# A change to a kernel

A Trainium2 kernel in Tile. Each change is traced through the code before it is run; then its result is given, and at the end why.

## The inputs

From the reference program:

~~~python
kernel_name = 'mk_macaron_d2_jaxref_r8_daa5a9'
~~~

The reference program's inputs, by name, type and shape:

~~~text
L0_attn_q: float32 [16, 256, 128]
L0_attn_w_qs: float32 [128, 1024]
L0_attn_w_ks: float32 [128, 1024]
L0_attn_w_vs: float32 [128, 1024]
L0_attn_w_rel_pos_k: float32 [192, 1024]
L0_attn_rel_embed_bias: float32 [1, 8, 1, 128]
L0_attn_rel_pos_bias: float32 [1, 8, 1, 128]
L0_attn_w_out: float32 [1024, 128]
L0_attn_b_out: float32 [128]
L0_ffn_wqkv: float32 [2, 128, 1536]
L0_ffn_q_scale: float32 [2, 64]
L0_ffn_k_scale: float32 [2, 64]
L0_ffn_wo: float32 [2, 512, 128]
L0_ffn_ln_g: float32 [2, 128]
L0_ffn_ln_b: float32 [2, 128]
L0_ffn_w1: float32 [2, 128, 682]
L0_ffn_b1: float32 [2, 682]
L0_ffn_w2: float32 [2, 341, 128]
L0_ffn_b2: float32 [2, 128]
L1_attn_in_w: float32 [128, 512]
L1_attn_in_b: float32 [512]
L1_attn_conv_w: float32 [4, 1, 256]
L1_attn_conv_b: float32 [256]
L1_attn_A: float32 [256, 16]
L1_attn_Dp: float32 [256]
L1_attn_B_w: float32 [256, 16]
L1_attn_B_b: float32 [16]
L1_attn_C_w: float32 [256, 16]
L1_attn_C_b: float32 [16]
L1_attn_dt_w: float32 [256, 256]
L1_attn_dt_b: float32 [256]
L1_attn_out_w: float32 [256, 128]
L1_attn_out_b: float32 [128]
L1_ffn_centroids: float32 [64, 128]
L1_ffn_expert_biases: float32 [64]
L1_ffn_Ws_up: float32 [128, 64]
L1_ffn_Ws_down: float32 [64, 128]
L1_ffn_W_up: float32 [64, 128, 64]
L1_ffn_W_down: float32 [64, 64, 128]
~~~

## The kernel

This version passes the check below. Parts that the changes do not touch are left out, as marked.

~~~python
import math
from contextlib import ExitStack
import numpy as np
import concourse.bass as bass
import concourse.tile as tile
from concourse import mybir
from concourse._compat import with_exitstack
F32 = mybir.dt.float32
F32R = mybir.dt.float32r
BF16 = mybir.dt.bfloat16
AF = mybir.ActivationFunctionType
ALU = mybir.AluOpType
AX = mybir.AxisListType
PSUM = bass.MemoryType.PSUM
DRAM = bass.MemoryType.DRAM
P = 128
NB, L, D = 16, 256, 128
NTOK = NB * L
T = 512
NCH = NTOK // T
H = 8
DH = 64
INNER = 512
HID = 341
KB = [(0, 128), (128, 128), (256, 85)]
E_, F_ = 64, 64
NST = 16
DI = 256
class Urgent:
    ev = 0
    def __init__(self, tc, eng):
        self.tc, self.eng = tc, eng
    def __getattr__(self, name):
        f = getattr(self.eng, name)
        def call(*args, **kw):
            if self.ev and any(isinstance(a, bass.AP) and a.space == PSUM for a in args[1:]):
                with self.tc.high_priority(offset=self.ev):
                    return f(*args, **kw)
            return f(*args, **kw)
        return call
PF = dict(ps=(1, 1, 1, 3), EV=300, NM=3, order='mpa', HLE='G', H2E='S', QBS='S', pt='VS', ot='SS', T1B=3, PRB=3, PTB=3, SQB=1, GP=100, lag=4, KT='V', VC='S', WOF=True, W2F=True)
PA = dict(ps=(2, 1, 2, 1, 1, 1), EV=300, order='arp', VT='VS', PE='VS', PT='VS', QH='SS', KH='S', lag=3, QB=4, PIB=5, PRB=2, PTB=2, SSB=3, NRM='GG', OH='S')
@with_exitstack
def kernel_body(ctx: ExitStack, tc: tile.TileContext, A: dict, out: bass.AP,
                        stages=("f", "a", "f", "m", "s", "m")):
    nc = tc.nc
    V, S, G, PE = Urgent(tc, nc.vector), Urgent(tc, nc.scalar), nc.gpsimd, nc.tensor
    cpool = ctx.enter_context(tc.tile_pool(name="const", bufs=1))
    psum = [None]
    lnp = ctx.enter_context(tc.tile_pool(name="ln", bufs=2))
    uid = [0]
    def nm(s):
        uid[0] += 1
        return f"{s}_{uid[0]}"
    def psum_tags(es, **bufs):
        psum[0] = (es.enter_context(tc.tile_pool(name=nm("psum"), bufs=1, space=PSUM)), bufs)
    def bank(tag="ps", n=1):
        pool, bufs = psum[0]
        return pool.tile([P, 512] if n == 1 else [P, n, 512], F32, tag=tag, name=nm(tag), bufs=bufs[tag])
    def xs(s):
        return xT[:, s // 2, (s % 2) * L:(s % 2 + 1) * L]
    def merge(*gens):
        gens = [[g, 0.0] for g in gens if g is not None]
        while gens:
            for e in list(gens):
                try:
                    next(e[0])
                except StopIteration:
                    gens.remove(e)
    def mm(o, a, b, start, stop):
        PE.matmul(o, a, b, start=start, stop=stop)
    def mm3(o, ah, al, bh, bl, start=True, stop=True):
        mm(o, ah, bh, start, False)
        mm(o, ah, bl, False, False)
        mm(o, al, bh, False, stop)
    def split(hi, lo, src, eng=None):
        e = eng or V
        e.tensor_copy(hi, src)
        e.tensor_tensor(lo, src, hi.bitcast(F32), ALU.subtract)
    def const(name, shape, src, dt=F32, eng=None):
        t = cpool.tile(shape, dt, tag=name, name=name)
        (eng or (nc.sync if dt == F32 else G)).dma_start(t, src)
        return t
    ident = const("ident", [P, P], A["c_ident"])
    identb = const("identb", [P, P], A["c_ident"], BF16)
    nhalf = cpool.tile([P, 16], F32, tag="nhalf", name="nhalf")
    G.memset(nhalf, -0.5)
    xT = cpool.tile([P, NCH, T], F32, tag="xT", name="xT")
    for c in range(NCH):
        nc.sync.dma_start(xT[:, c, :], A["xT"][:, c * T:(c + 1) * T])
    I32 = mybir.dt.int32
    def newton(x, pool):
        shp = list(x.shape)
        y = pool.tile(shp, F32, tag="nwy", name=nm("nwy"), bufs=2)
        t = pool.tile(shp, F32, tag="nwt", name=nm("nwt"), bufs=2)
        h = pool.tile(shp, F32, tag="nwh", name=nm("nwh"), bufs=2)
        V.tensor_scalar(t.bitcast(I32), x.bitcast(I32), 1, None, ALU.arith_shift_right)
        V.tensor_scalar(y.bitcast(I32), t.bitcast(I32), -1.0, float(0x5F3759DF), ALU.mult, ALU.add)
        V.tensor_scalar(h, x, -0.5, None, ALU.mult)
        for k in range(3):
            V.tensor_tensor(t, y, y, ALU.mult)
            V.tensor_tensor(t, t, h, ALU.mult)
            V.scalar_tensor_tensor(x if k == 2 else y, t, 1.5, y, ALU.add, ALU.mult)
    def rsqrt(dst, src, n):
        G.tensor_tensor(dst, src, nhalf[:, :n], ALU.pow)
    def ln_tok(tps, y):
        n, nt = len(tps), y.shape[1]
        w = P // n
        st = lnp.tile([P, nt, n, 6], F32, tag="st", name=nm("st"))
        mv = lnp.tile([P, nt, 2], F32, tag="mv", name=nm("mv"))
        ve = lnp.tile([P, nt], F32, tag="ve", name=nm("ve"))
        rs = lnp.tile([P, nt], F32, tag="rs", name=nm("rs"))
# ... lines 113 to 122 left out
    def ln_x(s, nt=2, tag="m"):
        tp = bank(tag)[:, :nt * P].rearrange("p (i d) -> p i d", i=nt)
        o = (s % 2) * L
        for i in range(nt):
            PE.transpose(tp[:, i, :], xT[:, s // 2, o + i * P:o + (i + 1) * P], ident)
        y = lnp.tile([P, nt, P], F32, tag="ytok", name=nm("ytok"))
        ln_tok([tp], y)
        yt = bank(tag)[:, :nt * P]
        for i in range(nt):
            PE.transpose(yt[:, i * P:(i + 1) * P], y[:, i, :], ident)
        return yt
    def hilo(pool, src, tag, n=T, bufs=None):
        hi = pool.tile([P, n], F32R, tag=tag + "h", name=nm(tag + "h"), bufs=bufs)
        lo = pool.tile([P, n], F32R, tag=tag + "l", name=nm(tag + "l"), bufs=bufs)
        S.copy(hi, src)
        V.tensor_tensor(lo, src, hi.bitcast(F32), ALU.subtract)
        return hi, lo
    def stage_ffn():
        with ExitStack() as es:
            Urgent.ev = PF["EV"]
            ps_ = PF["ps"]
            psum_tags(es, qk=1, tr=ps_[0], sc=ps_[1], tp=ps_[2], m=ps_[3])
            EN = dict(V=V, S=S, G=G)
            cp = lambda e: S.copy if e == "S" else EN[e].tensor_copy
            wp = es.enter_context(tc.tile_pool(name=nm("fw"), bufs=1))
            NQ, NY, NV, GR, W2F, WOF = 4, 2, 3, min(8, NB), PF['W2F'], PF['WOF']
            SQB, T1B, PRB, PTB = PF["SQB"], PF["T1B"], PF["PRB"], PF["PTB"]
            HLE, H2E, YG, NM = EN[PF["HLE"]], cp(PF["H2E"]), False, PF["NM"]
            wqh = wp.tile([P, 2, 1536], F32R, name="wqh")
            wql = wp.tile([P, 2, 1536], F32R, name="wql")
            if WOF:
                wof = wp.tile([P, 2, 4, P], F32, name="wof")
            else:
                woh = wp.tile([P, 2, 4, P], F32R, name="woh")
                wol = wp.tile([P, 2, 4, P], F32R, name="wol")
            w1h = wp.tile([P, 2, 2 * HID + 2], F32R, name="w1h")
            w1l = wp.tile([P, 2, 2 * HID + 2], F32R, name="w1l")
            if W2F:
                w2f = wp.tile([P, 2, 3, P], F32, name="w2f")
            else:
                w2h = wp.tile([P, 2, 3, P], F32R, name="w2h")
                w2l = wp.tile([P, 2, 3, P], F32R, name="w2l")
            b1e = wp.tile([P, 2, 6], F32, name="b1e")
            b2t = wp.tile([P, 2], F32, name="b2t")
            lgb = wp.tile([P, 2, 2], F32, name="lgb")
            ct = wp.tile([P, 2, 2, 2, DH], F32, name="ct")
            stb = wp.tile([P, 2, 2, 2, DH], F32, name="stb")
            masks = wp.tile([P, 2, 512], BF16, name="masks")
            qbd = [wp.tile([P, 4, 2, P], F32, name=f"qbd{i}") for i in range(NQ)]
            for t in qbd:
                G.memset(t, 0.0)
            h2s = [wp.tile([P, T], F32, name=f"h2s{i}") for i in range(2)]
            hhs = [(wp.tile([P, L], F32R, name=f"hh{i}"), wp.tile([P, L], F32R, name=f"hl{i}")) for i in range(2)]
            vss = [wp.tile([P, H, DH], F32, name=f"vs{i}") for i in range(2 * NV)]
# ... lines 177 to 181 left out
            for k in range(NV):
                G.memset(vss[2 * k][0:64], 0.0)
            stage = es.enter_context(ExitStack())
            wsp = stage.enter_context(tc.tile_pool(name=nm("fwst"), bufs=2))
            qsb = wsp.tile([P, 2, 2, DH], F32, tag="qsb", name=nm("qsb"), bufs=1)
            qsr = wsp.tile([P, 2, 2, DH], F32, tag="qsr", name=nm("qsr"), bufs=1)
# ... lines 188 to 195 left out
            cr = wsp.tile([P, 2, 2, 2, DH], F32, tag="cr", name=nm("cr"), bufs=1)
# ... lines 197 to 199 left out
            for l in range(2):
                for par in range(2):
                    V.tensor_tensor(ct[:, l, par, :, :], cr[:, 0, par, :, :], qsb[:, l, :, :], ALU.mult)
                    V.tensor_tensor(stb[:, l, par, :, :], cr[:, 1, par, :, :], qsr[:, l, :, :], ALU.mult)
            for l in range(2):
                w = wsp.tile([P, 1536], F32, tag="wst", name=nm("wst"))
                nc.sync.dma_start(w, A["wqkv"][l])
                split(wqh[:, l, :], wql[:, l, :], w)
                if WOF:
                    nc.sync.dma_start(wof[:, l], A["wo"][l].rearrange("(k p) d -> p k d", p=P))
                else:
                    w = wsp.tile([P, 1536], F32, tag="wst", name=nm("wst"))
# ... lines 212 to 214 left out
                w = wsp.tile([P, 1536], F32, tag="wst", name=nm("wst"))
                nc.sync.dma_start(w[:, :2 * HID], A["w1"][l])
                bp = bank("m")
                for j in range(6):
                    o, n = KB[j % 3]
                    o += HID * (j // 3)
                    mm(bp[:n, j:j + 1], w[:, o:o + n], lgb[:, l, 1:2], True, True)
                    V.tensor_tensor(b1e[:n, l, j:j + 1], bp[:n, j:j + 1], b1e[:n, l, j:j + 1], ALU.add)
                V.tensor_scalar(w[:, :2 * HID], w[:, :2 * HID], lgb[:, l, 0:1], None, ALU.mult)
                split(w1h[:, l, :2 * HID], w1l[:, l, :2 * HID], w[:, :2 * HID])
                if W2F:
                    for k, (o, n) in enumerate(KB):
                        nc.sync.dma_start(w2f[:n, l, k], A["w2"][l, o:o + n, :])
                    continue
                w = wsp.tile([P, 1536], F32, tag="wst", name=nm("wst"))
# ... lines 230 to 233 left out
            hp = es.enter_context(tc.tile_pool(name=nm("fh"), bufs=2))
            tp_ = es.enter_context(tc.tile_pool(name=nm("ft"), bufs=2))
            sp = es.enter_context(tc.tile_pool(name=nm("fs"), bufs=4))
            cnt = dict(q=0, z=0, h=0, v=0)
            def nxt(k, lst):
                t = lst[cnt[k] % len(lst)]
                cnt[k] += 1
                return t
            def project(l, s, st):
                if l == 0 and s % 2 == 0:
                    yt = ln_x(s, 4)
                    y = hp.tile([P, T], F32, tag="yT", name=nm("yT"), bufs=GR // 2 + 2)
# ... lines 246 to 251 left out
                for q in range(2):
                    pr_ = slice(64 * q, 64 * q + 64)
                    src, dh, dl = yT[pr_, :L - q], hh[pr_, q:], hl[pr_, q:]
                    S.copy(dh, src)
                    HLE.tensor_tensor(dl, src, dh.bitcast(F32), ALU.subtract)
                kT = tp_.tile([P, 4, L], F32, tag="kT", name=nm("kT"), bufs=2)
                yield
                vprev = None
                qbs, vts, tqs = [], [], []
                rr = sp.tile([P, 2, 2 * H], F32, tag="r", name=nm("r"), bufs=2)
                for par in range(2):
                    tok = slice(par * P, (par + 1) * P)
                    ps = bank("qk", 2)
                    for j in range(2):
# ... lines 266 to 268 left out
                    sq = tp_.tile([P, 2 * H, DH], F32, tag="sq", name=nm("sq"), bufs=SQB)
                    S.activation(sq, qk, AF.Square)
                    V.tensor_reduce(rr[:, par], sq, AX.X, ALU.add)
                    t1 = tp_.tile([P, 2, H, DH], F32, tag="t1", name=nm("t1"), bufs=T1B)
                    t2 = tp_.tile([P, 2, H, DH], F32, tag="t2", name=nm("t2"), bufs=1)
                    qk4 = ps.rearrange("p j (h d) -> p j h d", h=H)
                    V.tensor_tensor(t1, qk4, ct[:, l, par].unsqueeze(2).to_broadcast([P, 2, H, DH]), ALU.mult)
                    for q in range(2):
                        a, b = slice(32 * q, 32 * q + 32), slice(32 - 32 * q, 64 - 32 * q)
                        sb = stb[:, l, par, :, a].unsqueeze(2).to_broadcast([P, 2, H, 32])
                        V.tensor_tensor(t2[:, :, :, a], qk4[:, :, :, b], sb, ALU.mult)
                    t1 = t1.rearrange("p j h d -> p (j h) d")
# ... lines 281 to 286 left out
                    v = tp_.tile([P, H, DH], F32, tag="v", name=nm("v"), bufs=2 * NV)
                    cp(PF['VC'])(v, ps.rearrange("p (h d) -> p h d", h=H))
                    vs = nxt("v", vss)
                    nc.sync.dma_start(vs[64:128], v[0:64])
                    if par:
                        nc.sync.dma_start(vs[0:64], vprev[64:128])
                    vprev = v
# ... lines 294 to 297 left out
                newton(rf, sp)
                for par in range(2):
                    t1 = tqs[par]
                    G.tensor_tensor(t1, t1, rr[:, par].unsqueeze(2).to_broadcast([P, 2 * H, DH]), ALU.mult)
                    t1 = t1.rearrange("p h d -> p (h d)")
                    qb = nxt("q", qbd)
                    qbs.append(qb)
                    ps = bank("tr").rearrange("p (a w q) -> p a w q", a=4, w=2)
                    for a in range(4):
                        PE.transpose(ps[:, a], t1[:, a * P:(a + 1) * P], ident)
                    S.copy(qb[0:64, :, :, 0:64], ps[0:64])
                    cp(PF['QBS'])(qb[64:128, :, :, 64:128], ps[64:128])
                    yield
                    ps = bank("tr").rearrange("p (a q) -> p a q", a=4)
                    for a in range(4):
                        PE.transpose(ps[:, a], t1[:, 512 + a * P:512 + (a + 1) * P], ident)
                    cp(PF['KT'])(kT[:, :, par * P:(par + 1) * P], ps)
                    yield
                st["p"] = (qbs, kT, vts)
            def attend(l, s, st):
                qbs, kT, vts = st["p"]
                oh = hp.tile([P, 4, L], F32 if WOF else F32R, tag="oh", name=nm("oh"), bufs=3)
                ol = None if WOF else hp.tile([P, 4, L], F32R, tag="ol", name=nm("ol"), bufs=3)
                st["o"] = (oh, ol)
                for par in range(2):
                    tok = slice(par * P, (par + 1) * P)
                    pts = []
                    for wi in range(2):
# ... lines 326 to 335 left out
                        nm_ = sp.tile([P, 4], F32, tag="nm", name=nm("nm"))
                        sm = sp.tile([P, 4], F32, tag="sm", name=nm("sm"))
                        V.tensor_reduce(nm_, sc4, AX.X, ALU.max, negate=True)
                        pr = tp_.tile([P, 4, P], F32, tag="pr", name=nm("pr"), bufs=PRB)
# ... lines 340 to 348 left out
                        pt = tp_.tile([P, 4, P], F32, tag="pt", name=nm("pt"), bufs=PTB)
# ... lines 350 to 364 left out
            def mlp(l, s, sts):
                y1 = hp.tile([P, T], F32, tag="y1", name=nm("y1"), bufs=NY)
# ... lines 367 to 387 left out
                y = lnp.tile([P, 4, P], F32, tag="ytok", name=nm("ytok"))
# ... lines 389 to 395 left out
                g = hp.tile([P, 3, T], F32, tag="gelu", name=nm("gelu"))
# ... lines 397 to 408 left out
                acc = bank("m")
                if W2F:
                    for k3, (o, n) in enumerate(KB):
                        mm(acc, w2f[:n, l, k3, :], g[:n, k3], k3 == 0, k3 == 2)
                else:
                    gh = hp.tile([P, 3, T], F32R, tag="gh", name=nm("gh"))
                    gl = hp.tile([P, 3, T], F32R, tag="gl", name=nm("gl"))
# ... lines 416 to 419 left out
                yo = hp.tile([P, T], F32, tag="yT", name=nm("yT"), bufs=GR // 2 + 2)
# ... lines 421 to 426 left out
            def part(g, n):
                for _ in range(n):
                    if next(g, g) is g:
                        return
                    yield
            items = []
            for s0 in range(0, NB, GR):
                sts = [dict() for _ in range(GR)]
                for k in range(0, GR, 2):
                    sts[k]["pair"] = sts[k:k + 2]
                for l in range(2):
                    items += [(l, s0 + k, sts[k]) for k in range(GR)]
            n = len(items)
            m = None
            for k in range(n + PF["lag"]):
                j = k - PF["lag"]
                if j >= 0 and j % 2 == 0:
                    m = mlp(items[j][0], items[j][1], [items[j][2], items[j + 1][2]])
                    m1 = part(m, NM)
                elif j >= 0:
                    m1 = m
                gens = dict(m=m1 if j >= 0 else None,
                            a=attend(*items[k - 1]) if 0 <= k - 1 < n else None,
                            p=project(*items[k]) if k < n else None)
                merge(*(gens[o] for o in PF["order"]))
    def stage_attn():
        with ExitStack() as es:
            Urgent.ev = PA["EV"]
            psum_tags(es, **dict(zip(("qk", "pos", "con", "pT", "o", "acc"), PA["ps"])))
            EN = dict(V=V, S=S, G=G)
            cp = lambda e: S.copy if e == "S" else EN[e].tensor_copy
            wp = es.enter_context(tc.tile_pool(name=nm("aw"), bufs=1))
            dp = es.enter_context(tc.tile_pool(name=nm("ad"), bufs=6, space=DRAM))
            DM = H * P
            wh = {}
            sc = float(P) ** -0.5
            stage = es.enter_context(ExitStack())
            wsp = stage.enter_context(tc.tile_pool(name=nm("awst"), bufs=1))
            for n_ in ("qs", "ks", "vs"):
                wh[n_] = (wp.tile([P, DM], F32R, name=f"w{n_}h"), wp.tile([P, DM], F32R, name=f"w{n_}l"))
                w = wsp.tile([P, DM], F32, tag="wst", name=nm("wst"))
# ... lines 468 to 471 left out
            woh = wp.tile([P, H, P], F32R, name="waoh")
            wol = wp.tile([P, H, P], F32R, name="waol")
            w = wsp.tile([P, DM], F32, tag="wst", name=nm("wst"))
            nc.sync.dma_start(w.rearrange("p (h d) -> p h d", h=H), A["w_out"].rearrange("(h p) d -> p h d", p=P))
            split(woh, wol, w.rearrange("p (h d) -> p h d", h=H))
            bia = wp.tile([P, 2, H], F32, name="relb")
            nc.sync.dma_start(bia, A["relb"])
            bo = wp.tile([P, 1], F32, name="b_out")
            nc.sync.dma_start(bo, A["b_out"])
            rkh = wp.tile([P, H, 512], F32R, name="rkh")
            rkl = wp.tile([P, H, 512], F32R, name="rkl")
            pos = wsp.tile([P, 2, 512], F32, tag="pos", name="pos")
            nc.sync.dma_start(pos[:, 0, :], A["c_pos"][0:128, :])
            nc.sync.dma_start(pos[0:64, 1, :], A["c_pos"][128:192, :])
            wr = wsp.tile([P, 2, DM], F32, tag="wr", name="wr")
            nc.scalar.dma_start(wr[:, 0, :], A["w_rel"][0:128, :])
            nc.scalar.dma_start(wr[0:64, 1, :], A["w_rel"][128:192, :])
            for h in range(H):
                ps = bank("qk")
                hs = slice(h * P, (h + 1) * P)
                mm(ps, wr[:, 0, hs], pos[:, 0, :], True, False)
                mm(ps, wr[0:64, 1, hs], pos[0:64, 1, :], False, True)
                S.copy(rkh[:, h, :], ps)
                V.tensor_tensor(rkl[:, h, :], ps, rkh[:, h, :].bitcast(F32), ALU.subtract)
            stage.close()
            hp = es.enter_context(tc.tile_pool(name=nm("ah"), bufs=2))
            chunk = {}
            def project(c, h, st):
                if h == 0:
                    hh, hl = hilo(hp, ln_x(2 * c, 4, "qk"), "ay")
                    vt = hp.tile([P, 4, DM], F32, tag="av", name=nm("av"))
                    chunk[c] = dict(h=(hh, hl), v=vt)
                    yield
                    for i in range(4):
                        tok = slice(i * P, (i + 1) * P)
                        for j in range(2):
                            ps = bank("qk")
                            blk = slice(j * 512, (j + 1) * 512)
                            mm3(ps, hh[:, tok], hl[:, tok], wh["vs"][0][:, blk], wh["vs"][1][:, blk])
                            cp(PA['VT'][j])(vt[:, i, blk], ps)
                        yield
                hh, hl = chunk[c]["h"]
                hs = slice(h * P, (h + 1) * P)
                ps = bank("qk")
                mm3(ps, wh["qs"][0][:, hs], wh["qs"][1][:, hs], hh, hl)
                for j, nb in ((1, 2), (0, PA['QB'])):
                    qh = hp.tile([P, T], F32R, tag=f"q{j}h", name=nm("qh"), bufs=nb)
                    ql = hp.tile([P, T], F32R, tag=f"q{j}l", name=nm("ql"), bufs=nb)
                    if PA['QH'][j] == 'S':
                        S.activation(qh, ps, AF.Identity, bias=bia[:, j, h:h + 1])
                    else:
                        V.tensor_scalar(qh, ps, bia[:, j, h:h + 1], None, ALU.add)
                    V.scalar_tensor_tensor(ql, ps, bia[:, j, h:h + 1], qh.bitcast(F32), ALU.add, ALU.subtract)
                    st[j] = (qh, ql)
                yield
                ps = bank("qk")
                mm3(ps, wh["ks"][0][:, hs], wh["ks"][1][:, hs], hh, hl)
                st["k"] = hilo(hp, ps, "k", bufs=PA["QB"])
            def relpos(c, h, st):
                st["pi"] = []
                qh, ql = st[1]
                for s in range(2):
                    pe = hp.tile([P, 2, 384], F32, tag="pe", name=nm("pe"), bufs=2)
                    for t in range(2):
# ... lines 536 to 538 left out
                        mm3(ps[:, :384], qh[:, tok], ql[:, tok], rkh[:, h, r0:r0 + 384], rkl[:, h, r0:r0 + 384])
                        cp(PA['PE'][t])(pe[:, t, :], ps[:, :384])
                        yield
                    dr = dp.tile([2, P, 384], F32, tag="dr", name=nm("dr"))
                    nc.sync.dma_start(dr.rearrange("t p k -> p t k"), pe)
                    pi = hp.tile([P, 2, L], F32, tag="pi", name=nm("pi"), bufs=PA["PIB"])
# ... lines 545 to 548 left out
            def attend(c, h, st):
                hs = slice(h * P, (h + 1) * P)
                qh, ql = st[0]
                kh, kl = st["k"]
                vt = chunk[c]["v"]
                po = bank("o")
                for s in range(2):
# ... lines 556 to 558 left out
                    pr = hp.tile([P, 2, L], F32, tag="pr", name=nm("pr"), bufs=PA["PRB"])
                    sm = hp.tile([P, 2], F32, tag="sm", name=nm("sm"), bufs=4)
                    nmx = hp.tile([P, 2], F32, tag="nmx", name=nm("nmx"), bufs=4)
# ... lines 562 to 564 left out
                    for t in range(2):
                        ss = hp.tile([P, L], F32, tag="ss", name=nm("ss"), bufs=PA["SSB"])
                        V.tensor_tensor_reduce(ss, ps[:, t], pi[:, t, :], -1.0, 3.0e38, ALU.add, ALU.min, nmx[:, t:t + 1])
                        S.activation(pr[:, t], ss, AF.Exp, bias=nmx[:, t:t + 1], scale=-1.0, accum_out=sm[:, t:t + 1])
                    V.reciprocal(sm, sm)
                    for t in range(2):
                        EN[PA['NRM'][t]].tensor_scalar(pr[:, t], pr[:, t], sm[:, t:t + 1], 1.0, ALU.mult, ALU.mult)
                    yield
                    pt_ = bank("pT").rearrange("p (b q) -> p b q", b=2)
                    for t in range(2):
                        for b in range(2):
                            PE.transpose(pt_[:, b, t * P:(t + 1) * P], pr[:, t, b * P:(b + 1) * P], ident)
                    pt = hp.tile([P, 2, L], F32, tag="pt", name=nm("pt"), bufs=PA["PTB"])
                    cp(PA['PT'][s])(pt, pt_)
                    for b in range(2):
                        mm(po[:, seq], vt[:, 2 * s + b, hs], pt[:, b, :], b == 0, b == 1)
                    yield
                oh, ol = hilo(hp, po, "o")
# ... lines 583 to 586 left out
                if h == H - 1:
                    V.scalar_tensor_tensor(xT[:, c, :], acc, bo, xT[:, c, :], ALU.add, ALU.add)
            items = [(c, h, dict()) for c in range(NCH) for h in range(H)]
            n = len(items)
            for k in range(n + PA["lag"]):
                j = k - PA["lag"]
                gens = dict(a=attend(*items[j]) if 0 <= j < n else None,
                            r=relpos(*items[k - 1]) if 0 <= k - 1 < n else None,
                            p=project(*items[k]) if k < n else None)
                merge(*(gens[o] for o in PA["order"]))
    NP_ = E_ // 2
    CG = 2
    def moe_weights(wp):
        W = {}
        W["uph"] = wp.tile([P, NP_, P], F32R, name="uph")
        W["upl"] = wp.tile([P, NP_, P], F32R, name="upl")
        W["dn"] = wp.tile([P, NP_, P], F32, name="dn")
        for n_, shp in (("ce", [P, E_]), ("su", [P, F_])):
            W[n_ + "h"] = wp.tile(shp, F32R, name=n_ + "h")
            W[n_ + "l"] = wp.tile(shp, F32R, name=n_ + "l")
        W["sd"] = wp.tile([F_, D], F32, name="sd")
        W["eb"] = wp.tile([P, E_], F32, name="eb")
        return W
    def moe_load(W, st):
        for n_, shp in (("ce", [P, E_]), ("su", [P, F_])):
            w = st.tile([P, P], F32, tag="ws", name=nm("ws"))
# ... lines 613 to 617 left out
        for a0 in range(0, NP_, 8):
            a = slice(a0, a0 + 8)
            w = st.tile([P, 8, P], F32, tag="w", name=nm("w"))
            nc.sync.dma_start(w, A["w_up"].rearrange("k (a m) -> k a m", a=NP_)[:, a, :])
            split(W["uph"][:, a], W["upl"][:, a], w)
            nc.scalar.dma_start(W["dn"][:, a], A["w_down"].rearrange("(a p) d -> p a d", p=P)[:, a, :])
    def moe_pre(W, c, hp, dp, st):
        hh, hl = hilo(hp, ln_x(2 * c, 4, "pre"), "y")
        st["h"] = (hh, hl)
        yield
        af = bank("pre")[:, :4 * E_].rearrange("p (i e) -> p i e", i=4)
        for i in range(4):
            tok = slice(i * P, (i + 1) * P)
            mm3(af[:, i, :], hh[:, tok], hl[:, tok], W["ceh"], W["cel"])
        bi = hp.tile([P, 4, E_], F32, tag="bi", name=nm("bi"), bufs=1)
        V.tensor_tensor(bi, af, W["eb"].unsqueeze(1).to_broadcast([P, 4, E_]), ALU.add)
        sg = hp.tile([P, 4, E_], F32, tag="sg", name=nm("sg"), bufs=1)
        S.activation(sg, af, AF.Sigmoid)
        yield
        m8 = hp.tile([P, 4, 8], F32, tag="m8", name=nm("m8"), bufs=1)
        rp = hp.tile([P, 4, E_], F32, tag="rp", name=nm("rp"), bufs=1)
        for i in range(4):
            V.max(m8[:, i, :], bi[:, i, :])
            V.match_replace(rp[:, i, :], m8[:, i, :], bi[:, i, :], -3.0e38)
        V.tensor_tensor(rp, rp, bi, ALU.not_equal)
        G.tensor_tensor(sg, sg, rp, ALU.mult)
        sm = hp.tile([P, 4], F32, tag="gsm", name=nm("gsm"), bufs=1)
        V.tensor_reduce(sm, sg, AX.X, ALU.add)
        V.tensor_scalar(sm, sm, 1e-8, None, ALU.add)
        V.reciprocal(sm, sm)
        G.tensor_tensor(sg, sg, sm.unsqueeze(2).to_broadcast([P, 4, E_]), ALU.mult)
        yield
        ps = bank("pre")[:E_]
        for i in range(4):
            PE.transpose(ps[:, i * P:(i + 1) * P], sg[:, i, :], ident)
        cwT = hp.tile([E_, T], F32, tag="cwT", name=nm("cwT"), bufs=1)
        S.copy(cwT, ps)
        dr = dp.tile([E_, T], F32, tag="cw", name=nm("cwd"))
        nc.sync.dma_start(dr, cwT)
        st["cw"] = dr
    def moe_main(W, c, hp, st):
        hh, hl = st["h"]
        acc = bank("macc")
        cwb = None
        def down(a, g, kw):
            if a is None:
                mm(acc, W["sd"], g, True, False)
            else:
                mm(acc, W["dn"][:, a, :], g, False, a == NP_ - 1)
        ps = bank("up")
        mm3(ps[:F_], W["suh"], W["sul"], hh, hl)
        g = hp.tile([F_, T], F32, tag="shg", name=nm("shg"), bufs=1)
        S.activation(g, ps[:F_], AF.Silu)
        pend = [(None, g)]
        for a in range(NP_):
            if a % CG == 0:
                cwb = hp.tile([P, CG, T], F32, tag="cwb", name=nm("cwb"), bufs=4)
                src = st["cw"][2 * a:2 * a + 2 * CG, :].rearrange("(k j) t -> j k t", j=2)
                for j in range(2):
                    nc.sync.dma_start(cwb[64 * j:64 * j + 64], src[j].partition_broadcast(F_))
            ps = bank("up")
            mm3(ps, W["uph"][:, a, :], W["upl"][:, a, :], hh, hl)
            g = hp.tile([P, T], F32, tag="mg", name=nm("mg"), bufs=4)
            S.activation(g, ps, AF.Silu)
            (G if a % 5 in (1, 3) else V).tensor_tensor(g, g, cwb[:, a % CG, :], ALU.mult)
            pend.append((a, g))
            if len(pend) > 2:
                down(*pend.pop(0), None)
            yield
        for p_ in pend:
            down(*p_, None)
        V.scalar_tensor_tensor(xT[:, c, :], acc, 0.5, xT[:, c, :], ALU.mult, ALU.add)
    NG = 4
    def ssm_weights(wp):
        W = {}
        for n_, shp in (("in", [1, 512]), ("dt", [2, DI]), ("ow", [2, D]), ("bc", [2, 64])):
            W[n_ + "h"] = wp.tile([P] + shp, F32R, name=n_ + "h")
            W[n_ + "l"] = wp.tile([P] + shp, F32R, name=n_ + "l")
        for n_, shp in (("in_b", [P, 4]), ("conv_w", [P, 2, 4]), ("conv_b", [P, 2]), ("Amat", [P, 2, NST]),
                        ("Dp", [P, 2]), ("dt_b", [P, 2]), ("out_b", [P, 1]), ("bc_b", [64, 1])):
            W[n_] = wp.tile(shp, F32, name="s_" + n_)
            nc.scalar.dma_start(W[n_], A[n_])
        W["bsel"] = wp.tile([64, 32], F32R, name="bsel")
        G.dma_start(W["bsel"], A["c_bsel"])
        W["xz"] = wp.tile([P, 2, 2, L + 3], F32, name="xz")
        G.memset(W["xz"], 0.0)
        W["dA"] = [wp.tile([P, 2, 2, L], F32, name=f"dA{i}") for i in range(NG + 2)]
        for t in W["dA"]:
            G.memset(t[:, :, :, 0:1], 0.0)
        W["n"] = 0
        return W
    def ssm_load(W, st):
        def load(n_, shp, src):
            w = st.tile([P, 512], F32, tag="w", name=nm("w"))
            v = w[:, :shp[0] * shp[1]].rearrange("p (a b) -> p a b", a=shp[0])
            for dst, s_ in src:
                nc.sync.dma_start(v[:, :, dst], s_)
            split(W[n_ + "h"], W[n_ + "l"], v)
        load("in", [1, 512], [(slice(0, 512), A["in_w"].unsqueeze(1))])
        load("dt", [2, DI], [(slice(0, DI), A["dt_w"].rearrange("(k p) m -> p k m", p=P))])
        load("ow", [2, D], [(slice(0, D), A["out_w"].rearrange("(k p) m -> p k m", p=P))])
        bw, cw = (A[k].rearrange("(k p) m -> p k m", p=P) for k in ("B_w", "C_w"))
        load("bc", [2, 64], [(slice(0, 16), bw), (slice(16, 32), cw), (slice(32, 48), bw), (slice(48, 64), cw)])
    def ssm_chunk(W, c, hp):
        hh, hl = hilo(hp, ln_x(2 * c, 4, "sm"), "sy", bufs=1)
        xz = W["xz"]
        gt = hp.tile([P, 2, T], F32, tag="gate", name=nm("gate"), bufs=1)
        for j in range(4):
            ps = bank("sm")
            blk = slice(j * P, (j + 1) * P)
            mm3(ps, W["inh"][:, 0, blk], W["inl"][:, 0, blk], hh, hl)
            if j < 2:
                S.activation(xz[:, j, :, 1:L + 1], ps.rearrange("p (s t) -> p s t", s=2), AF.Identity,
                             bias=W["in_b"][:, j:j + 1])
            else:
                S.activation(gt[:, j - 2, :], ps, AF.Silu, bias=W["in_b"][:, j:j + 1])
            yield
        xc = hp.tile([P, 2, T], F32, tag="xc", name=nm("xc"), bufs=1)
        xh = hp.tile([P, 2, T], F32R, tag="xch", name=nm("xch"), bufs=1)
        xl = hp.tile([P, 2, T], F32R, tag="xcl", name=nm("xcl"), bufs=1)
        for j in range(2):
# ... lines 739 to 745 left out
            yield
        pb = bank("sm")
        for k in range(2):
            mm3(pb[:64], W["bch"][:, k, :], W["bcl"][:, k, :], xh[:, k, :], xl[:, k, :], k == 0, k == 1)
        bf = hp.tile([64, T], F32, tag="bf", name=nm("bf"), bufs=1)
        bc = hp.tile([64, T], F32R, tag="bc", name=nm("bc"), bufs=1)
        S.activation(bf, pb[:64], AF.Identity, bias=W["bc_b"])
        V.tensor_copy(bc, bf)
        V.tensor_tensor(bc[32:64], bf[32:64], bc[32:64].bitcast(F32), ALU.subtract)
        yield
        dt = hp.tile([P, 2, T], F32, tag="dt", name=nm("dt"), bufs=1)
        ex = hp.tile([P, 2, T], F32, tag="ex", name=nm("ex"), bufs=1)
        u = hp.tile([P, 2, T], F32, tag="u", name=nm("u"), bufs=1)
        for m in range(2):
            ps = bank("sm")
            blk = slice(m * P, (m + 1) * P)
            for k in range(2):
# ... lines 763 to 765 left out
            yield
        with tc.high_priority():
            S.activation(ex, ex, AF.Exp, scale=-1.0)
            V.tensor_scalar(u, ex, 1.0, None, ALU.add)
# ... lines 770 to 772 left out
            V.tensor_tensor(dt, dt, u, ALU.add)
        yield
        dx = hp.tile([P, 2, T], F32, tag="ex", name=nm("dx"), bufs=1)
        V.tensor_tensor(dx, dt, xc, ALU.mult)
        yy = hp.tile([P, 2, T], F32, tag="u", name=nm("yy"), bufs=1)
        dt4 = dt.rearrange("p j (s t) -> p j s t", s=2)
        for n in range(NST):
            if n % NG == 0:
                das = []
                with tc.high_priority():
                    for n2 in range(n, n + NG):
                        dA = W["dA"][W["n"] % len(W["dA"])]
                        W["n"] += 1
                        das.append(dA)
                        for j in range(2):
                            S.activation(dA[:, j, :, 1:], dt4[:, j, :, 1:], AF.Exp, scale=W["Amat"][:, j, n2:n2 + 1])
            dA = das[n % NG]
            pB = bank("bc")
            mm(pB, W["bsel"][:, n:n + 1].to_broadcast([64, P]), bc, True, True)
            pC = bank("bc")
            mm(pC, W["bsel"][:, 16 + n:17 + n].to_broadcast([64, P]), bc, True, True)
            hb = hp.tile([P, 2, T], F32, tag="hb", name=nm("hb"), bufs=2)
            V.tensor_tensor(hb, pB.unsqueeze(1).to_broadcast([P, 2, T]), dx, ALU.mult)
            yield
            hs_ = hp.tile([P, 2, T], F32, tag="hs", name=nm("hs"), bufs=2)
            V.tensor_tensor_scan(hs_.rearrange("p a b -> p (a b)"), dA.rearrange("p a s t -> p (a s t)"),
                                 hb.rearrange("p a b -> p (a b)"), 0.0, ALU.mult, ALU.add)
            yield
            if n == 0:
                V.tensor_tensor(yy, pC.unsqueeze(1).to_broadcast([P, 2, T]), hs_, ALU.mult)
            else:
                V.tensor_tensor(hs_, pC.unsqueeze(1).to_broadcast([P, 2, T]), hs_, ALU.mult)
                G.tensor_tensor(yy, yy, hs_, ALU.add)
            yield
        for j in range(2):
            V.scalar_tensor_tensor(yy[:, j, :], xc[:, j, :], W["Dp"][:, j:j + 1], yy[:, j, :], ALU.mult, ALU.add)
        G.tensor_tensor(yy, yy, gt, ALU.mult)
        yh = hp.tile([P, 2, T], F32R, tag="xch", name=nm("yh"), bufs=1)
        yl = hp.tile([P, 2, T], F32R, tag="xcl", name=nm("yl"), bufs=1)
        V.tensor_copy(yh, yy)
        G.tensor_tensor(yl, yy, yh.bitcast(F32), ALU.subtract)
        yield
        acc = bank("sm")
        for j in range(2):
            mm3(acc, W["owh"][:, j, :], W["owl"][:, j, :], yh[:, j, :], yl[:, j, :], j == 0, j == 1)
        V.scalar_tensor_tensor(xT[:, c, :], acc, W["out_b"], xT[:, c, :], ALU.add, ALU.add)
    def stage_tail(which):
        with ExitStack() as es:
            psum_tags(es, up=3, macc=1, pre=1, sm=1, bc=2)
            wp = es.enter_context(tc.tile_pool(name=nm("mw"), bufs=1))
            dp = es.enter_context(tc.tile_pool(name=nm("md"), bufs=3, space=DRAM))
            wm = moe_weights(wp) if "m" in which else None
            ws = ssm_weights(wp) if "s" in which else None
            with ExitStack() as e2:
                st = e2.enter_context(tc.tile_pool(name=nm("mst"), bufs=2))
                if wm:
                    moe_load(wm, st)
                if ws:
                    ssm_load(ws, st)
            hp = es.enter_context(tc.tile_pool(name=nm("mh"), bufs=2))
            if which == ["m", "s", "m"]:
                order = []
                for k in range(NCH + 2):
                    o = []
                    if k < NCH:
                        o.append((k, 0))
                    if 0 <= k - 2:
                        o.append((k - 2, 1))
                    order.append(o)
                sts = {}
                flat = [i for o in order for i in o]
                nextof = dict(zip(flat, flat[1:]))
                def moes(slot, o):
                    for it in o:
                        n_ = nextof.get(it)
                        ahead = n_ is not None and (n_[1] == 0 or n_[0] + 2 <= slot)
                        if it not in sts:
                            sts[it] = {}
                            yield from moe_pre(wm, it[0], hp, dp, sts[it])
                        main = moe_main(wm, it[0], hp, sts[it])
                        for k, _ in enumerate(main):
                            if k == NP_ // 2 and ahead:
                                sts[n_] = {}
                                pre = moe_pre(wm, n_[0], hp, dp, sts[n_])
                            if k >= NP_ // 2 and k % 2 == 0 and ahead:
                                next(pre, None)
                            yield
                        if ahead:
                            for _ in pre:
                                yield
                        if it[1] == 1:
                            nc.sync.dma_start(out[:, it[0] * T:(it[0] + 1) * T], xT[:, it[0], :])
                for k, o in enumerate(order):
                    merge(moes(k, o), ssm_chunk(ws, k - 1, hp) if 0 <= k - 1 < NCH else None)
                return
            for c in range(NCH):
                for k in which:
                    if k == "m":
                        st = {}
                        merge(moe_pre(wm, c, hp, dp, st))
                        merge(moe_main(wm, c, hp, st))
                    else:
                        merge(ssm_chunk(ws, c, hp))
                nc.sync.dma_start(out[:, c * T:(c + 1) * T], xT[:, c, :])
    tail = [k for k in stages if k in "ms"]
# ... lines 878 to 883 left out
def _positional_embed(seq_len, feature_size):
    import jax
    import jax.numpy as jnp
    from jax.scipy.special import gammaln, xlogy
    with jax.default_device(jax.devices("cpu")[0]):
        dist = jnp.arange(-seq_len + 1, seq_len, dtype=jnp.float32)
        n = feature_size // 6
# ... lines 891 to 901 left out
        probs = jnp.exp(log_un - log_norm) + 1e-08
        f_gam = probs / jnp.max(probs, axis=-1, keepdims=True)
        emb = jnp.concatenate([f_exp, f_cm, f_gam], axis=-1)
        emb = jnp.concatenate([emb, jnp.sign(dist)[:, None] * emb], axis=-1)
        return np.asarray(emb, dtype=np.float32)
def _consts():
# ... lines 908 to 913 left out
    c["c_mask"] = np.stack([np.tile(m0, (1, 4)), np.tile(m1, (1, 4))], 1).astype(np.float32)
# ... lines 915 to 970 left out
def kernel(**inputs):
# ... lines 972 to 975 left out
    for k, v in _layout(inputs).items():
        arrays[f"in_{k}_dram"] = v
        aps[k] = nc.dram_tensor(f"in_{k}_dram", v.shape, mybir.dt.from_np(v.dtype), kind="ExternalInput").ap()
    out = nc.dram_tensor("out_0_dram", (D, NTOK), F32, kind="ExternalOutput").ap()
    with tile.TileContext(nc, schedule_with_timeline_sim=True) as tc:
        kernel_body(tc, aps, out)
    r = run_bass_kernel_spmd(nc, [arrays], core_ids=[0])
    return np.ascontiguousarray(r.results[0]["out_0_dram"].T).reshape(NB, L, D)
~~~

## The check

Each version is built for the chip and then run in the instruction-level simulator with its race detector on. The run must end, and the outputs must be finite and agree with the reference within bounds. A version can fail by a data race, a semaphore race, a deadlock, NaN or inf, wrong values, a read of memory that it has not written, or a refusal by the build. The simulator fills memory that was never written with NaN and refuses most reads of bytes that still belong to an earlier tile. Tile gives a tile its slot at its first write; tiles of one tag take their slots in the order in which the code first writes them, while other ready work may be reordered; a deadlock over slots is found when the kernel is built.

## Change 1, to the kernel above

~~~diff
--- before.py
+++ after.py
@@ -38,8 +38,9 @@
                     return f(*args, **kw)
             return f(*args, **kw)
         return call
-PF = dict(ps=(1, 1, 1, 3), EV=300, NM=3, order='mpa', HLE='G', H2E='S', QBS='S', pt='VS', ot='SS', T1B=3, PRB=3, PTB=3, SQB=1, GP=100, lag=4, KT='V', VC='S', WOF=True, W2F=True)
-PA = dict(ps=(2, 1, 2, 1, 1, 1), EV=300, order='arp', VT='VS', PE='VS', PT='VS', QH='SS', KH='S', lag=3, QB=4, PIB=5, PRB=2, PTB=2, SSB=3, NRM='GG', OH='S')
+PF = dict(ps=(1, 1, 1, 3), EV=300, NM=5, order='mpa', HLE='G', H2E='S', QBS='S', pt='VS', ot='SS', T1B=3, PRB=3, PTB=3, SQB=1, GP=100, lag=4, KT='V', VC='S', WOF=True, W2F=True)
+PA = dict(ps=(2, 2, 1, 1, 1, 1), EV=150, order='par', VT='VS', PE='VS', PT='VS', QH='SS', KH='S', lag=3, QB=5, PIB=5, PRB=2, PTB=2, SSB=2, NRM='GG', OH='S')
+PX = dict(ps=(2, 1, 1, 2, 2), EV=30, order='sm', CWP='GVGVG', NG=4, PEND=1, HP=300, MG=4, CWB=4, HB=3, HS=2, XH='V', XL='G', YG='G', PL='G', DAB=4, AH=8, STEP=1)
 @with_exitstack
 def kernel_body(ctx: ExitStack, tc: tile.TileContext, A: dict, out: bass.AP,
                         stages=("f", "a", "f", "m", "s", "m")):
@@ -671,23 +672,23 @@
         pend = [(None, g)]
         for a in range(NP_):
             if a % CG == 0:
-                cwb = hp.tile([P, CG, T], F32, tag="cwb", name=nm("cwb"), bufs=4)
+                cwb = hp.tile([P, CG, T], F32, tag="cwb", name=nm("cwb"), bufs=PX["CWB"])
                 src = st["cw"][2 * a:2 * a + 2 * CG, :].rearrange("(k j) t -> j k t", j=2)
                 for j in range(2):
                     nc.sync.dma_start(cwb[64 * j:64 * j + 64], src[j].partition_broadcast(F_))
             ps = bank("up")
             mm3(ps, W["uph"][:, a, :], W["upl"][:, a, :], hh, hl)
-            g = hp.tile([P, T], F32, tag="mg", name=nm("mg"), bufs=4)
+            g = hp.tile([P, T], F32, tag="mg", name=nm("mg"), bufs=PX["MG"])
             S.activation(g, ps, AF.Silu)
-            (G if a % 5 in (1, 3) else V).tensor_tensor(g, g, cwb[:, a % CG, :], ALU.mult)
+            dict(G=G, V=V)[PX['CWP'][a % len(PX['CWP'])]].tensor_tensor(g, g, cwb[:, a % CG, :], ALU.mult)
             pend.append((a, g))
-            if len(pend) > 2:
+            if len(pend) > PX['PEND']:
                 down(*pend.pop(0), None)
             yield
         for p_ in pend:
             down(*p_, None)
         V.scalar_tensor_tensor(xT[:, c, :], acc, 0.5, xT[:, c, :], ALU.mult, ALU.add)
-    NG = 4
+    NG = PX['NG']
     def ssm_weights(wp):
         W = {}
         for n_, shp in (("in", [1, 512]), ("dt", [2, DI]), ("ow", [2, D]), ("bc", [2, 64])):
@@ -701,7 +702,7 @@
         G.dma_start(W["bsel"], A["c_bsel"])
         W["xz"] = wp.tile([P, 2, 2, L + 3], F32, name="xz")
         G.memset(W["xz"], 0.0)
-        W["dA"] = [wp.tile([P, 2, 2, L], F32, name=f"dA{i}") for i in range(NG + 2)]
+        W["dA"] = [wp.tile([P, 2, 2, L], F32, name=f"dA{i}") for i in range(NG + PX['DAB'])]
         for t in W["dA"]:
             G.memset(t[:, :, :, 0:1], 0.0)
         W["n"] = 0
@@ -779,7 +780,7 @@
         for n in range(NST):
             if n % NG == 0:
                 das = []
-                with tc.high_priority():
+                with tc.high_priority(offset=PX["HP"]):
                     for n2 in range(n, n + NG):
                         dA = W["dA"][W["n"] % len(W["dA"])]
                         W["n"] += 1
@@ -791,10 +792,10 @@
             mm(pB, W["bsel"][:, n:n + 1].to_broadcast([64, P]), bc, True, True)
             pC = bank("bc")
             mm(pC, W["bsel"][:, 16 + n:17 + n].to_broadcast([64, P]), bc, True, True)
-            hb = hp.tile([P, 2, T], F32, tag="hb", name=nm("hb"), bufs=2)
+            hb = hp.tile([P, 2, T], F32, tag="hb", name=nm("hb"), bufs=PX["HB"])
             V.tensor_tensor(hb, pB.unsqueeze(1).to_broadcast([P, 2, T]), dx, ALU.mult)
             yield
-            hs_ = hp.tile([P, 2, T], F32, tag="hs", name=nm("hs"), bufs=2)
+            hs_ = hp.tile([P, 2, T], F32, tag="hs", name=nm("hs"), bufs=PX["HS"])
             V.tensor_tensor_scan(hs_.rearrange("p a b -> p (a b)"), dA.rearrange("p a s t -> p (a s t)"),
                                  hb.rearrange("p a b -> p (a b)"), 0.0, ALU.mult, ALU.add)
             yield
@@ -818,7 +819,8 @@
         V.scalar_tensor_tensor(xT[:, c, :], acc, W["out_b"], xT[:, c, :], ALU.add, ALU.add)
     def stage_tail(which):
         with ExitStack() as es:
-            psum_tags(es, up=3, macc=1, pre=1, sm=1, bc=2)
+            Urgent.ev = PX["EV"]
+            psum_tags(es, **dict(zip(("up", "macc", "pre", "sm", "bc"), PX["ps"])))
             wp = es.enter_context(tc.tile_pool(name=nm("mw"), bufs=1))
             dp = es.enter_context(tc.tile_pool(name=nm("md"), bufs=3, space=DRAM))
             wm = moe_weights(wp) if "m" in which else None
@@ -851,10 +853,10 @@
                             yield from moe_pre(wm, it[0], hp, dp, sts[it])
                         main = moe_main(wm, it[0], hp, sts[it])
                         for k, _ in enumerate(main):
-                            if k == NP_ // 2 and ahead:
+                            if k == PX["AH"] and ahead:
                                 sts[n_] = {}
                                 pre = moe_pre(wm, n_[0], hp, dp, sts[n_])
-                            if k >= NP_ // 2 and k % 2 == 0 and ahead:
+                            if k >= PX["AH"] and k % 2 == 0 and ahead:
                                 next(pre, None)
                             yield
                         if ahead:
@@ -863,7 +865,8 @@
                         if it[1] == 1:
                             nc.sync.dma_start(out[:, it[0] * T:(it[0] + 1) * T], xT[:, it[0], :])
                 for k, o in enumerate(order):
-                    merge(moes(k, o), ssm_chunk(ws, k - 1, hp) if 0 <= k - 1 < NCH else None)
+                    gens = dict(m=moes(k, o), s=ssm_chunk(ws, k - 1, hp) if 0 <= k - 1 < NCH else None)
+                    merge(*(gens[o] for o in PX["order"]))
                 return
             for c in range(NCH):
                 for k in which:
~~~

### Trace

**Step 1. The diff, hunk by hunk.**
- PF: `NM` 3→5 moves the point where an `mlp` generator is cut between two trips. No shapes change.
- PA: PSUM `pos` 1→2 and `con` 2→1. `EV` goes 300→150, `order` 'arp'→'par', `QB` 4→5 (tags q0h, q0l, kh, kl) and `SSB` 3→2 (tag ss).
- PX is a new dict of constants for the tail.
- `moe_main`: `CWB=4` and `MG=4` are unchanged counts. The engine of the `cwb` multiply follows 'GVGVG', and `PEND` goes 2→1.
- `NG` stays 4. `dA` grows from `NG + 2` = 6 to `NG + 4` = 8 tiles.
- `dA` activations: `high_priority(offset=300)`.
- `HB=3` takes hb from 2 to 3. `HS=2` leaves hs as it was.
- `stage_tail`: `Urgent.ev` = 30. PSUM becomes up 2, macc 1, pre 1, sm 2, bc 2.
- `moes`: the look-ahead starts at k = 8 in place of 16.
- `merge` order becomes s, then m.

**Step 2. NM=5.** Does the `mlp` split lose or repeat work? `part(m, NM)` takes up to five nexts from `m`. On the odd j, `m1 = m` continues the same generator, so nothing is dropped. The reads of `oh` move earlier or stay where they were. For pair (0,1), `mlp` starts at k = 4. In that trip `attend` handles item 3, whose `oh` takes item 0's slot of three, and m precedes a in 'mpa'. The body of `mlp` is partly left out, but the split only advances its steps. Project of (1,0) runs at k = 8, after `mlp` of items 0 and 1 at k = 4 and 5.

**Step 3. PA PSUM.** The sum is 2+2+1+1+1+1 = 8 banks, which is exactly the memory. The bank calls of `con` and `pos` are left out. `attend` reads its `ps` in `V.tensor_tensor_reduce(ss, ps[:, t], ...)` for t = 0 and 1 before the next s, so one score bank serialises the two sequences, provided the hidden lines allocate it there.

**Step 4. Order 'par' and the rings.** Can project k take a slot that attend k-3 still needs? At k = 3, project writes q0 of item 3 while items 0 to 2 live. That is four live sets against five. At k = 5, item 5 takes item 0's slot, which was finished in trip 3.
- q1 has two slots: relpos of item k-1 reads one while project k writes the other.
- pi has five slots. In trip k, relpos's second tile is number 2(k-1)+1, whose slot held number 2(k-3), the first half of item k-3. `attend` reads that half in its early steps, and relpos allocates its second tile only after four yields. The a generator still precedes r in 'par', so that relation is kept.
- ss with two slots is written and read by adjacent lines for each t.

**Step 5. SBUF of the attention stage, in bytes per partition.** Common to all stages: xT 8·512·4 = 16384, ident 512, identb 256, nhalf 64. The ln pool adds ytok 2·2048 = 4096, st at least 192, and mv, ve and rs 192 with 32-byte padding. Common total: 21696.
- Weights: 24576 + 8192 + 32768 + 96 = 65632.
- hp: ay 8192, av 32768, q1 8192, q0 20480, k 20480, pe 6144, pi 10240, pr 4096, pt 4096, ss 2048, o 8192, sm and nmx 256. Sum 125184.

The total is 212512. The Trainium skill's SBUF page gives 224 KiB active less 16 KiB of descriptor scratch, about 208 KiB = 212992. The visible tiles fit with 480 bytes over, and hidden tiles could decide it. This remains open.

**Step 6. moe_main.** Does `PEND=1` break the accumulation group? Initially `pend=[(None,g)]`. At a = 0 the length becomes 2, so the shared entry is popped with start True. At a = 1, entry 0 is popped. At a = 31, entry 30 is popped, and the tail loop issues 31 with stop True. The order and the flags are intact. With `MG=4`, at most two mg tiles are pending. For a = 0, 2 and 4 the multiply is on G; `g` and `cwb` are both SBUF, so GpSimd never touches PSUM.

**Step 7. Tail PSUM and order.** 2+1+1+2+2 = 8 banks. `dict(zip(...))` supplies all five tags that the code uses. Slot k runs `ssm_chunk(k-1)`, whose first moe was completed in slot k-1. In slot k, moe (k-2,1) follows ssm k-2 of slot k-1. The name `o` in `gens[o] for o in PX["order"]` is local to the generator expression, and `moes(k, o)` is bound earlier.

**Step 8. AH=8.** Does the earlier `moe_pre` read a stale chunk? For (2,0) in slot 2 the next item is (0,1), and 0+2 ≤ 2 holds; ssm 0 was emitted in slot 1. For (6,1) in slot 8 the next is (7,1), and 9 ≤ 8 is false, so nothing is started early. `pre` is created at k = 8 before its first `next`. yh and yl have two slots for the current and next items.

**Step 9. SBUF of the tail stage.** Eight dA tiles and three hb tiles add 2·4096 + 4096 = 12288 bytes. Are they affordable? All of these pools are open together.
- Common, from step 5: 21696.
- moe weights: uph, upl and dn 3·16384 = 49152; ce 512, su 512, sd 512, eb 256. Sum 50944.
- ssm weights: in 4096, dt 4096, ow 2048, bc 1024, small vectors padded 352, bsel 128, xz 4160, dA 8·4096 = 32768. Sum 48672.
- hp, moe part: y h/l 8192, bi, sg and rp 3072, m8 128, gsm 32, cwT 2048, shg 2048, cwb 16384, mg 8192. Sum 40096.
- hp, ssm part: sy 4096, gate 4096, xc, xch and xcl 12288, bf and bc 4096, dt, ex and u 12288, hb 12288, hs 8192. Sum 57344. The tiles dx, yy, yh and yl reuse the tags ex, u, xch and xcl.

Total: 21696 + 50944 + 48672 + 40096 + 57344 = 218752.

**Step 10. Against the limit.** 218752 − 212992 = 5760 bytes too many, before any tile in the hidden lines of `ssm_chunk`. The earlier version sums to 206464, which fits, so the count agrees with the passing code. Leaving out all padding changes tens of bytes only. The staging pool `mst` closes with `e2` before `hp` opens and is not counted. `wp` stays open through `es`, so dA and hb are reserved together. Lines 972 to 975, which create the core object, are left out; a smaller scratch area there cannot be excluded.

**Step 11. Weighing.** The control flow, PSUM counts, accumulation flags and ring orders close. The space total does not: the tail pools pass the usable SBUF by more than 5 KiB on every schedule, and the attention stage is within 480 bytes of the limit. The builder is expected to refuse the kernel for lack of SBUF before anything runs. The remaining doubt is the exact usable size.

Verdict before the run: the build refuses it (chance of passing: 21 in 100).

### Result

The version was refused by the build.

~~~text
ValueError: Not enough space for pool "mh_6422" with 95.15625 kb per partition, max_allocated=0 in MemoryType.SB. There was 89.375 kb per partition left
  Pool allocated at kernel.py:834
  line 984, in kernel: kernel_body(tc, aps, out)
~~~

## Trying a fix

Steps 9 and 10 found this. Pool "mh" asks 95.15625 kb, exactly step 9's 40096 + 57344 = 97440 bytes, against 89.375 kb (91520): 5920 short. `DAB=4` added 8192 bytes, `HB=3` 4096. `DAB=2` alone returns enough and keeps the third hb slot.

~~~diff
--- before.py
+++ after.py
@@ -41,5 +41,5 @@
 PF = dict(ps=(1, 1, 1, 3), EV=300, NM=5, order='mpa', HLE='G', H2E='S', QBS='S', pt='VS', ot='SS', T1B=3, PRB=3, PTB=3, SQB=1, GP=100, lag=4, KT='V', VC='S', WOF=True, W2F=True)
 PA = dict(ps=(2, 2, 1, 1, 1, 1), EV=150, order='par', VT='VS', PE='VS', PT='VS', QH='SS', KH='S', lag=3, QB=5, PIB=5, PRB=2, PTB=2, SSB=2, NRM='GG', OH='S')
-PX = dict(ps=(2, 1, 1, 2, 2), EV=30, order='sm', CWP='GVGVG', NG=4, PEND=1, HP=300, MG=4, CWB=4, HB=3, HS=2, XH='V', XL='G', YG='G', PL='G', DAB=4, AH=8, STEP=1)
+PX = dict(ps=(2, 1, 1, 2, 2), EV=30, order='sm', CWP='GVGVG', NG=4, PEND=1, HP=300, MG=4, CWB=4, HB=3, HS=2, XH='V', XL='G', YG='G', PL='G', DAB=2, AH=8, STEP=1)
 @with_exitstack
 def kernel_body(ctx: ExitStack, tc: tile.TileContext, A: dict, out: bass.AP,
~~~

Six dA tiles leave 91520 + 8192 = 99712 bytes for the 97440 of "mh", so 2272 remain. The ring of six is the one that passed before. The earlier stages' pools were admitted before the refusal. What stays untested is the schedule: single `con` bank, two `up` banks, `NM=5`, `AH=8` and the new orders could hide a slot deadlock, though the printed lifetimes close. Chance of passing: 89 in 100.

The patched version passed the check.

The run confirms that the pool fits with six dA tiles and that no deadlock hid behind the refusal; the patched version was not run on a chip. The patch cures the fault. It gives up the whole dA enlargement, so the four dA tiles of the next group again find two spare tiles instead of four. `DAB=3` with `HB=2` frees the same 8192 bytes, untested. No hunk was tested alone.

## Why change 1 failed

The rule is the message's: a pool must fit in what the open pools leave. While `hp` opens, `cpool`, `lnp` and the tail's `wp` are still open, so the dA list in `wp` shrinks the room for a pool that it is no part of. Before the change, six dA tiles and two hb tiles took 12288 bytes less together, and the stage had 6368 bytes to spare.

On a chip. The build refuses this version, so no program exists and nothing reaches a chip.

The trace in hindsight. The forecast was right. Steps 9 and 10 decided it: the count for `hp` is exact, so no left-out line of `ssm_chunk` takes further space in that pool.

Step 10 is false in "changes tens of bytes only": its padding comes to 240 bytes, namely 64 for ve and rs, 144 for the small vectors, 16 for xz and 16 for gsm. Its "5760 bytes too many" is 5920 by the message; the 160 bytes lie outside the pool, in tiles of left-out lines or in the limit; the printed lines do not show which.

The limit of 212992, left in doubt, is not settled exactly: the 91520 left plus the 121312 that the trace counts for the rest make 212832, which is 160 less. Whether the attention stage of step 5 fits is settled: it does, since the refusal came in the later tail and the patched version passes with the same PA.

To carry over. When a change raises the number or the size of tiles in a stage, add up every pool open together, in bytes per partition, including persistent lists such as dA that sit in another pool than the one that will be refused.
